# Rescheduling of the start-up group, the opening-group vector steps, the tensor-engine warm-up matmuls, and the order and pacing of the last tiles' finishing work

A Trainium2 kernel in raw Bass, reviewed for correctness before it was run.

## The reference

~~~python
import numpy as np
import jax
import jax.numpy as jnp
def _softmax(x, axis=-1):
    return jax.nn.softmax(x, axis=axis)
def _gelu(x):
    return jax.nn.gelu(x, approximate=True)
def _silu(x):
    return jax.nn.silu(x)
def _sigmoid(x):
    return jax.nn.sigmoid(x)
def _layernorm(x, axis=-1, eps=1e-05):
    m = jnp.mean(x, axis=axis, keepdims=True)
    v = jnp.var(x, axis=axis, keepdims=True)
    return (x - m) / jnp.sqrt(v + eps)
def _scatter_add(tgt, idx, src, axis=0):
    return tgt.at[idx].add(src)
def _segment_sum(src, seg, n):
    return jax.ops.segment_sum(src, seg, n)
kernel_name = 'mk_sandwich_d1_jaxref_r2_2a031b'
def setup_inputs(seed: int=0):
    np.random.seed(seed)
    _w = jnp.asarray
    def _L0_attn_setup():
        import jax, jax.numpy as jnp
        import numpy as np
        NEG = 10000.0
        key = jax.random.key(seed)
        ks = jax.random.split(key, 5)
        B, S, D = (2, 1024, 512)
        std = 1.0 / np.sqrt(D)
        return {'x': jax.random.normal(ks[0], (B, S, D), dtype=jnp.float32), 'Wq': jax.random.normal(ks[1], (D, D), dtype=jnp.float32) * std, 'bq': jnp.zeros((D,), jnp.float32), 'Wk': jax.random.normal(ks[2], (D, D), dtype=jnp.float32) * std, 'bk': jnp.zeros((D,), jnp.float32), 'Wv': jax.random.normal(ks[3], (D, D), dtype=jnp.float32) * std, 'bv': jnp.zeros((D,), jnp.float32), 'Wo': jax.random.normal(ks[4], (D, D), dtype=jnp.float32) * std, 'bo': jnp.zeros((D,), jnp.float32)}
    _L0_attn_in = _L0_attn_setup()
    def _L0_ffn_setup():
        import jax, jax.numpy as jnp
        import numpy as np
        B, L, C1, C2, K, K_IN = (4, 512, 512, 512, 32, 32)
        BN_EPS = 1e-05
        def _gated_bottleneck(x2d, conv_w, conv_b, gamma, beta, lin_w, lin_b):
            n = x2d.shape[0]
            g = conv_w.shape[0]
            xc = jnp.einsum('ngf,gf->ng', x2d.reshape(n, g, 4), conv_w) + conv_b
            mean = jnp.mean(xc, axis=0)
            var = jnp.mean((xc - mean) ** 2, axis=0)
            xn = (xc - mean) * jax.lax.rsqrt(var + BN_EPS) * gamma + beta
            xa = jax.nn.gelu(xn, approximate=False)
            return xa @ lin_w.T + lin_b
        key = jax.random.key(seed)
        ks = jax.random.split(key, 8)
        g = C1 // 4
        w_std = (2.0 / C2) ** 0.5
        lin_std = (1.0 / g) ** 0.5
        return {'x': jax.random.normal(ks[0], (B, L, C1), jnp.float32), 'weight': jax.random.normal(ks[1], (C1, C2), jnp.float32) * w_std, 'bias': jnp.zeros((C2,), jnp.float32), 'so_conv_w': jax.random.normal(ks[2], (g, 4), jnp.float32) * 0.5, 'so_conv_b': jnp.zeros((g,), jnp.float32), 'so_gamma': jnp.ones((g,), jnp.float32), 'so_beta': jnp.zeros((g,), jnp.float32), 'so_lin_w': jax.random.normal(ks[3], (C2, g), jnp.float32) * lin_std, 'so_lin_b': jnp.zeros((C2,), jnp.float32), 'si_conv_w': jax.random.normal(ks[4], (g, 4), jnp.float32) * 0.5, 'si_conv_b': jnp.zeros((g,), jnp.float32), 'si_gamma': jnp.ones((g,), jnp.float32), 'si_beta': jnp.zeros((g,), jnp.float32), 'si_lin_w': jax.random.normal(ks[5], (C1, g), jnp.float32) * lin_std, 'si_lin_b': jnp.zeros((C1,), jnp.float32)}
    _L0_ffn_in = _L0_ffn_setup()
    _d = {'L0_attn_x': _L0_attn_in['x'], 'L0_attn_Wq': _L0_attn_in['Wq'], 'L0_attn_bq': _L0_attn_in['bq'], 'L0_attn_Wk': _L0_attn_in['Wk'], 'L0_attn_bk': _L0_attn_in['bk'], 'L0_attn_Wv': _L0_attn_in['Wv'], 'L0_attn_bv': _L0_attn_in['bv'], 'L0_attn_Wo': _L0_attn_in['Wo'], 'L0_attn_bo': _L0_attn_in['bo'], 'L0_ffn_weight': _L0_ffn_in['weight'], 'L0_ffn_bias': _L0_ffn_in['bias'], 'L0_ffn_so_conv_w': _L0_ffn_in['so_conv_w'], 'L0_ffn_so_conv_b': _L0_ffn_in['so_conv_b'], 'L0_ffn_so_gamma': _L0_ffn_in['so_gamma'], 'L0_ffn_so_beta': _L0_ffn_in['so_beta'], 'L0_ffn_so_lin_w': _L0_ffn_in['so_lin_w'], 'L0_ffn_so_lin_b': _L0_ffn_in['so_lin_b'], 'L0_ffn_si_conv_w': _L0_ffn_in['si_conv_w'], 'L0_ffn_si_conv_b': _L0_ffn_in['si_conv_b'], 'L0_ffn_si_gamma': _L0_ffn_in['si_gamma'], 'L0_ffn_si_beta': _L0_ffn_in['si_beta'], 'L0_ffn_si_lin_w': _L0_ffn_in['si_lin_w'], 'L0_ffn_si_lin_b': _L0_ffn_in['si_lin_b']}
    _x0 = _d['L0_attn_x']
    _d['L0_attn_x'] = jax.random.normal(jax.random.fold_in(jax.random.key(seed), 1), (4, 2048, 512), dtype=_x0.dtype)
    del _x0
    return _d
def reference(L0_attn_x, L0_attn_Wq, L0_attn_bq, L0_attn_Wk, L0_attn_bk, L0_attn_Wv, L0_attn_bv, L0_attn_Wo, L0_attn_bo, L0_ffn_weight, L0_ffn_bias, L0_ffn_so_conv_w, L0_ffn_so_conv_b, L0_ffn_so_gamma, L0_ffn_so_beta, L0_ffn_so_lin_w, L0_ffn_so_lin_b, L0_ffn_si_conv_w, L0_ffn_si_conv_b, L0_ffn_si_gamma, L0_ffn_si_beta, L0_ffn_si_lin_w, L0_ffn_si_lin_b):
    def _L0_attn_ref(x, Wq, bq, Wk, bk, Wv, bv, Wo, bo):
        import jax, jax.numpy as jnp
        import numpy as np
        NEG = 10000.0
        q = jax.nn.relu(x @ Wq + bq)
        k = jax.nn.relu(x @ Wk + bk)
        v = jax.nn.relu(x @ Wv + bv)
        D = q.shape[-1]
        e = jnp.einsum('bqd,bkd->bqk', q, k) / jnp.sqrt(jnp.float32(D))
        S = e.shape[-1]
        causal = (jnp.arange(S)[None, :] > jnp.arange(S)[:, None]).astype(e.dtype)
        e = e - NEG * causal[None, :, :]
        e = jnp.exp(e - jnp.max(e, axis=-1, keepdims=True))
        attn = e / jnp.sum(e, axis=-1, keepdims=True)
        y = jnp.einsum('bqk,bkd->bqd', attn, v)
        return jax.nn.relu(y @ Wo + bo)
    def _L0_ffn_ref(x, weight, bias, so_conv_w, so_conv_b, so_gamma, so_beta, so_lin_w, so_lin_b, si_conv_w, si_conv_b, si_gamma, si_beta, si_lin_w, si_lin_b):
        import jax, jax.numpy as jnp
        import numpy as np
        B, L, C1, C2, K, K_IN = (4, 512, 512, 512, 32, 32)
        BN_EPS = 1e-05
        def _gated_bottleneck(x2d, conv_w, conv_b, gamma, beta, lin_w, lin_b):
            n = x2d.shape[0]
            g = conv_w.shape[0]
            xc = jnp.einsum('ngf,gf->ng', x2d.reshape(n, g, 4), conv_w) + conv_b
            mean = jnp.mean(xc, axis=0)
            var = jnp.mean((xc - mean) ** 2, axis=0)
            xn = (xc - mean) * jax.lax.rsqrt(var + BN_EPS) * gamma + beta
            xa = jax.nn.gelu(xn, approximate=False)
            return xa @ lin_w.T + lin_b
        b, l, c1 = x.shape
        c2 = weight.shape[1]
        x2d = x.reshape(b * l, c1)
        bi = jnp.arange(b)[:, None, None]
        li = jnp.arange(l)[None, :, None]
        score_out = jax.nn.softmax(_gated_bottleneck(x2d, so_conv_w, so_conv_b, so_gamma, so_beta, so_lin_w, so_lin_b).reshape(b, l, c2), axis=-1)
        s_v_out, s_i_out = jax.lax.top_k(score_out, K)
        full = jnp.einsum('blc,co->blo', x, weight)
        out_k = jnp.take_along_axis(full, s_i_out, axis=-1) * s_v_out
        out_branch = jnp.zeros((b, l, c2), x.dtype).at[bi, li, s_i_out].add(out_k)
        score_in = jax.nn.softmax(_gated_bottleneck(x2d, si_conv_w, si_conv_b, si_gamma, si_beta, si_lin_w, si_lin_b).reshape(b, l, c1), axis=-1)
        s_v_in, s_i_in = jax.lax.top_k(score_in, K_IN)
        x_gated = jnp.take_along_axis(x, s_i_in, axis=-1) * s_v_in
        x_sparse = jnp.zeros((b, l, c1), x.dtype).at[bi, li, s_i_in].add(x_gated)
        in_branch = jnp.einsum('blc,co->blo', x_sparse, weight)
        return out_branch + in_branch + bias
    x = L0_attn_x
    x = x + _layernorm(_L0_attn_ref(_layernorm(x, axis=-1), L0_attn_Wq, L0_attn_bq, L0_attn_Wk, L0_attn_bk, L0_attn_Wv, L0_attn_bv, L0_attn_Wo, L0_attn_bo), axis=-1)
    x = x + _layernorm(_L0_ffn_ref(_layernorm(x, axis=-1), L0_ffn_weight, L0_ffn_bias, L0_ffn_so_conv_w, L0_ffn_so_conv_b, L0_ffn_so_gamma, L0_ffn_so_beta, L0_ffn_so_lin_w, L0_ffn_so_lin_b, L0_ffn_si_conv_w, L0_ffn_si_conv_b, L0_ffn_si_gamma, L0_ffn_si_beta, L0_ffn_si_lin_w, L0_ffn_si_lin_b), axis=-1)
    return x
_drawn_inputs = setup_inputs
def setup_inputs(seed=0):
    import zlib
    import numpy as np
    out = dict(_drawn_inputs(seed))
    spreads = {'L0_attn_bq': (0.0, 0.8),
     'L0_attn_bk': (0.0, 0.8),
     'L0_attn_bv': (0.0, 0.1),
     'L0_attn_bo': (0.0, 0.1),
     'L0_ffn_bias': (0.0, 0.1),
     'L0_ffn_so_conv_b': (0.0, 0.8),
     'L0_ffn_so_gamma': (1.0, 0.6),
     'L0_ffn_so_beta': (0.0, 0.8),
     'L0_ffn_so_lin_b': (0.0, 0.8),
     'L0_ffn_si_conv_b': (0.0, 0.8),
     'L0_ffn_si_gamma': (1.0, 0.6),
     'L0_ffn_si_beta': (0.0, 0.8),
     'L0_ffn_si_lin_b': (0.0, 0.8)}
    factors = {'L0_ffn_weight': 3.065,
     'L0_ffn_so_conv_w': 4.731,
     'L0_ffn_so_lin_w': 4.507,
     'L0_ffn_si_conv_w': 4.934,
     'L0_ffn_si_lin_w': 4.665}
    for name, (base, spread) in spreads.items():
        noise = np.random.default_rng([zlib.crc32(name.encode()), seed]).standard_normal(out[name].shape)
        drawn = base * np.exp(spread * noise) if base else spread * noise
        out[name] = jnp.asarray(drawn.astype(out[name].dtype))
    for name, factor in factors.items():
        out[name] = (out[name] * factor).astype(out[name].dtype)
    return out
~~~

## The kernel before

This version passed the check below.

Parts that the change does not touch are left out, as marked.

~~~python
from contextlib import ExitStack
import numpy as np
import concourse.bass as bass
from concourse import mybir
F32 = mybir.dt.float32
F16 = mybir.dt.float16
ALU = mybir.AluOpType
ACT = mybir.ActivationFunctionType
AX = mybir.AxisListType
P = 128
B, S, D = 4, 2048, 512
G = D // 4
C = D // P
TILES = S // P
GROUP = 4
GROUPS = TILES // GROUP
TOPK = 32
EPS = 1e-5
NEG = 10000.0
W_SCALE = 2.0 ** 8
A_SCALE = 2.0 ** 5
P_SCALE = 2.0 ** 13
QKV_DOWN = A_SCALE / (W_SCALE * W_SCALE)
S_SCALE = 1.0 / (A_SCALE * A_SCALE * float(np.sqrt(np.float32(D))))
V_DOWN = 1.0 / W_SCALE
O_GAIN = P_SCALE * A_SCALE
FF_SCALE = W_SCALE * W_SCALE
def chunks_of(t):
    return t // GROUP + 1
NG = B * GROUPS
TS = B * TILES
HALF = 8
HALVES = HALF * (NG + 1) + 5
VQK = ("v", "q", "k")
W_PIECES = ((2, 0, 128), (2, 128, 512), (0, 0, 512), (1, 0, 512), (3, 0, 512))
# ... lines 36 to 41 left out
FIRST = len(VQK) * C
QUARTERS = 7
STAGE = (1, 3, 0, 2)
SLOTS = ((0, 2), (2, 4), (4, 6), (6, 7))
STORED = ((0, 2), (4, 6), (6, 8), (3, 4))
SLOT_OF = (0, 2, 1, 3, 4, 5, 6)
# ... lines 48 to 53 left out
def first_tiles(g):
    return 0 < g <= NG and GROUP * (g - 1) % TILES == 0
def opening(g):
    return 0 < g <= NG and GROUP * (g - 1) % TILES in (0, GROUP)
def split_ahead(g):
    return max((u for u in range(1, g) if not opening(u)), default=None)
def due_late(H, lag, fourth):
    T = due(H, lag)
    if T is not None and T % GROUP < GROUP - 1:
        return T
    T = due(H, fourth)
# ... lines 65 to 140 left out
def layer_block(nc, x, wqkvo, bqkv, bo, ffw, ffb, linw, linb, convw, chan, ident, negid, mask, out):
    ctx = ExitStack()
    with ctx:
        def sem(name):
            return ctx.enter_context(nc.semaphore(name))
        def sig(name, step=1):
            return Count(sem(name), step)
        x1_d = nc.dram_tensor("x1_scratch", [TS, P, D], F32, kind="Internal").ap()
        h2_d = nc.dram_tensor("h2_scratch", [TS, P, D], F32, kind="Internal").ap()
        wc_d = nc.dram_tensor("wc_scratch", [len(VQK), P, 8, 1024], F16, kind="Internal").ap()
        xc_d = nc.dram_tensor("xc_scratch", [TS, P, 2 * P], F32, kind="Internal").ap()
        x_t = x.rearrange("b (t p) d -> (b t) p d", p=P)
        psum = ctx.enter_context(nc.psum_tensor("psum", [P, 8, 512], F32))
        M_BANK = [psum[:, n, :] for n in range(6)]
        Y_BANK = [psum[:, n, :] for n in (6, 7)]
        def keep(name, shape, dt):
            return ctx.enter_context(nc.sbuf_tensor(name, shape, dt))
# ... lines 158 to 164 left out
        with ExitStack() as actx:
            def sa(name, shape, dt):
                return actx.enter_context(nc.sbuf_tensor(name, shape, dt))
# ... lines 168 to 206 left out
        with ExitStack() as bctx:
            def sc(name, shape, dt):
                return bctx.enter_context(nc.sbuf_tensor(name, shape, dt))
# ... lines 210 to 263 left out
        A_BANK, C_BANK, B_BANK = M_BANK[0:3]
        P_BANKS = (A_BANK, C_BANK, B_BANK, A_BANK, C_BANK, A_BANK, B_BANK)
# ... lines 266 to 327 left out
        OWN = TS - GROUP
        SHORT = TS - 2
# ... lines 330 to 374 left out
        LAG_IN, LAG_STAT, LAG_NORM, LAG_OUT = 2, 3, 4, 5
        TOP_STEPS = 2 * (2 * (TOPK // 8) - 1)
# ... lines 377 to 415 left out
        LAST = TS - 1
# ... lines 417 to 422 left out
        L_BANK = [psum[:, n, :] for n in (0, 1)]
        HT_BANK, XT_BANK = psum[:, 2, :], psum[:, 3, :]
        F_BANK, I_BANK = psum[:, 4, :], psum[:, 5, :]
        X_BANKS = psum[:, 6:8, :].rearrange("p b (t r n) -> p (b t) r n", t=2, r=2)
        S_BANK = psum[:, 5, :]
        ct_ps = sig("ct_ps")
        OUT, IN = 0, 1
        PREP = HALF * NG
# ... lines 431 to 434 left out
        with nc.Block() as block:
            @block.sync
            def _(sp):
# ... lines 438 to 443 left out
                def transpose_h(g, *qs):
                    for q in qs:
                        if q < 4 and g > 2:
                            sp.wait_ge(vqk_ps.sem, vqk_ps.at(product_at("k", g - 2, 3 if opening(g - 2) else q)))
                        if q >= 4 and split_ahead(g) is not None:
                            sp.wait_ge(vqk_ps.sem, vqk_ps.at(product_at("k", split_ahead(g), q)))
# ... lines 450 to 519 left out
                def load_x1(n):
                    need(sp, out_ok, n - 8)
                    sp.wait_ge(x1_out[n % 4].sem, x1_out[n % 4].at(n // 4))
                    sp.dma_start(x1[:, n % 8, :], x1_d[n]).then_inc(x1_in[n % 8].sem, 16)
                def store(n):
                    sp.wait_ge(out_ok.sem, out_ok.at(n))
                    sp.dma_start(out[n], zn_of(n)).then_inc(out_st[n % 2].sem, 16)
# ... lines 527 to 549 left out
                for H in range(PREP + 4):
# ... lines 551 to 571 left out
                    if H in (6, 10):
                        store_mixed("v" if H == 6 else "q")
                    if h == 7 and g + 1 < NG and not opening(g + 1):
                        transpose_h(g + 1, 4, 5, 6)
                    if h == 7 and g < NG:
# ... lines 577 to 603 left out
                store_xc(TS - 1)
                store_h2(TS - 1)
                for i in range(TS):
                    if live(i, -2) and i >= 1:
                        load_h2(i + 2)
                    if i % GROUP == 2 and i // GROUP + 2 < TS // GROUP:
                        load_conv(i // GROUP + 2)
                    if i >= 3:
                        load_x1(i)
                    if live(i, LAG_OUT):
                        store(i - LAG_OUT)
                store(LAST - 4)
                store_last(LAST - 1, 0)
                store_last(LAST, 1)
                store(LAST - 3)
                store_last(LAST - 2, 2)
                for s in out_st:
                    sp.wait_ge(s.sem, s.at(TS // 2 - 1))
            @block.tensor
            def _(pe):
                def three(outp, n, total, stat, mov):
                    for k, (a, c) in enumerate(((0, 0), (0, 1), (1, 0))):
                        mm = nc.tensor.matmul(outp, stat(a), mov(c), start=(n == 0 and k == 0),
                                              stop=(n == total - 1 and k == 2))
                    return mm
                def take_m(item):
                    n = m_place[item]
# ... lines 631 to 758 left out
                for H in range(HALVES):
                    for kind, *at in pe_items(H):
                        if kind in VQK:
                            project(kind, *at)
                        elif kind == "products":
                            products(*at)
                        elif kind == "outputs":
                            outputs(*at)
                        elif kind == "vo":
                            values(*at)
                        elif kind == "s":
                            scores(*at)
                        elif kind == "pv":
                            product(*at)
                        else:
                            pilot_mean(*at)
                def conv_columns(k):
# ... lines 776 to 781 left out
                    mm.then_inc(ct_ps.sem, 1)
                def keep_warm(n, bank=F_BANK):
                    for c in range(n):
                        nc.tensor.matmul(bank, fw[:, 0, 0, 0:P], fw[:, 0, c % C, :], start=True, stop=True, skip_group_check=True)
# ... lines 786 to 794 left out
                    for m, ready in ((0, dev_last), (1, sq_last)):
                        pe.wait_ge(ready.sem, ready.at(T - OWN))
                        for s in range(2):
                            mm = add_sum(dev_of(T), m, s, False, T == TS - 1 and m + s == 2)
                    mm.then_inc(sums_ps.sem, 1)
                pe.wait_ge(vo_lo.sem, vo_lo.at(TS - 1))
                pe.wait_ge(s_ev.sem, s_ev.at(chunk_at(TS, 0) - 1))
                pe.wait_ge(lin_in, 16 * 3)
                pe.wait_ge(lin_lo, 1)
                pe.wait_ge(fw_hi, 1)
                earlier_sums()
                for T in range(OWN, TS - 1):
                    tile_sums(T)
                keep_warm(4)
                pe.wait_ge(o_ev.sem, o_ev.at(TS - 1))
                conv_columns(0)
                pe.wait_ge(rsd2_ok.sem, rsd2_ok.at(TS - 1))
                keep_warm(8)
                pe.wait_ge(pr_ok.sem, pr_ok.at(2 * (TS - 1) + 1))
                keep_warm(8)
                tile_sums(TS - 1)
                keep_warm(6)
                def first_logits():
                    for s in range(2):
                        nc.tensor.matmul(L_BANK[s], ones[:], lb[:, s, :], start=True, stop=False)
                    for s in range(2):
                        pe.wait_ge(gelu_ok.sem, gelu_ok.at(s))
                        nc.tensor.matmul(L_BANK[s], xa[:, 0, 0, s, :], lw[:, s, :], start=False, stop=True).then_inc(lg_ps.sem, 1)
                def logits(n):
                    slot, j = (n // GROUP) % 2, n % GROUP
                    pe.wait_ge(gelu_ok.sem, gelu_ok.at(gelu_at(n)))
                    for s in range(2):
# ... lines 827 to 839 left out
                for i in range(LAST):
                    if live(i, -1):
                        logits(i + 1)
                    if i == 1:
                        keep_warm(4, I_BANK)
                    if i and i % GROUP == 0 and i // GROUP + 1 < TS // GROUP:
                        conv_columns(i // GROUP + 1)
# ... lines 847 to 858 left out
                    if i == 0:
                        keep_warm(7, I_BANK)
                    if live(i, 1):
                        pe.wait_ge(xs_ok.sem, xs_ok.at(m))
# ... lines 863 to 892 left out
                expand(L_BANK[1], xsT[:, m % 2], in_ps)
                pe.wait_ge(xs_last, 1)
                transposed(xs[:, i % 2, :], XT_BANK, xT_ps)
                pe.wait_ge(xT_hi.sem, xT_hi.at(i))
# ... lines 897 to 900 left out
            def _(act):
                def weight_hi(n):
# ... lines 903 to 905 left out
                    nc.scalar.activation(dst, w_stage[:, STAGE[w], :, a:b], ACT.Copy, scale=W_SCALE).then_inc(w_hi_ok.sem, 1)
                def mixed_hi(kind):
                    act.wait_ge(mix_ok, 4 * (VQK.index(kind) + 1))
                    nc.scalar.activation(mixed[kind][:, 0], w_stage[:, STAGE["qkv".index(kind)]], ACT.Copy, scale=W_SCALE) \
                        .then_inc(w_hi_ok.sem, 1)
                def hi_rows(j):
                    act.wait_ge(rows_ps.sem, rows_ps.at(j))
                    nc.scalar.activation(hT_first[:, 0, :, P * j:P * (j + 1)], Y_BANK[j % 2].rearrange("p (c n) -> p c n", c=C),
                                         ACT.Copy).then_inc(rows_hi.sem, 1)
                def hi_h(g, *qs):
                    for q in qs:
                        if opening(g) or q in (0, 2, 4):
# ... lines 918 to 923 left out
                        elif g > 1:
                            act.wait_ge(hT_in[n].sem, h_in(g - 1, n))
                        nc.scalar.activation(split_rows(q, 0), quarter(*(divmod(q, 2) if opening(g) else h_place(q))), ACT.Copy).then_inc(h_hi.sem, 1)
                def relu(kind, g, c):
                    n = plain_at(kind, c)
# ... lines 929 to 984 left out
                def hi_vo(g, j):
                    T = GROUP * g + j
# ... lines 987 to 1024 left out
                for H in range(PREP + 4):
# ... lines 1026 to 1031 left out
                    elif kind and opening(g):
# ... lines 1033 to 1042 left out
                        if h == 0:
                            late_norm(H)
                            exponential(s)
                    elif h == 0:
                        if kind:
                            copy_1(kind, g)
# ... lines 1049 to 1054 left out
                        exponential(s)
                    elif h == 1:
                        early = s_tile(H - 1)
                        if kind:
# ... lines 1059 to 1066 left out
                        hi_p(early, rest_of)
                    elif h in (2, 4):
                        if kind:
                            copy_1(kind, g)
# ... lines 1071 to 1078 left out
                        hi_p(s, rest_of)
                    elif h in (3, 5):
                        if kind:
                            hi_12(kind, g)
# ... lines 1083 to 1085 left out
                            hi_21(kind, g)
                            refill(kind, g, 3)
                    elif h == 7:
                        exponential(s)
                        for n, span in ((0, first), (1, rest_of)):
                            hi_vo(*st[n][1:])
                            hi_p(s, span)
                    elif h == 6:
                        for i in st:
                            hi_vo(*i[1:])
                    if H < 2:
                        weight_hi(3 + H)
                    if H in (5, 8, 10):
                        mixed_hi({5: "v", 8: "q", 10: "k"}[H])
                    if due(H, 0) is not None:
                        relu_o(due(H, 0))
                    if h and due_late(H, 1, 2) is not None:
                        normed(due_late(H, 1, 2))
                    if 3 <= h < (6 if opening(g + 1) else 7) and g + 1 < NG:
                        hi_h(g + 1, *((0, 2), (1,), (3,), (4, 5, 6))[h - 3])
                    if due(H, 4) == 0:
                        pilot_out(0)
                    if H == PREP + 1:
                        act.wait_ge(lin_in, 16 * 3)
                        nc.scalar.activation(lb_raw[:], lb_raw[:], ACT.Copy, scale=W_SCALE).then_inc(lb_ok, 1)
                        act.wait_ge(lb_ok, 1)
                        nc.scalar.activation(lb_hi[:], lb_raw[:], ACT.Copy).then_inc(lb_ok, 1)
                    if H == PREP + 3:
                        act.wait_ge(ffw_in, 16 * 2)
                        nc.scalar.activation(fw[:, 0], wstage[:], ACT.Copy, scale=W_SCALE).then_inc(fw_hi, 1)
                def residual_out(T):
                    act.wait_ge(xin_ok.sem, xin_ok.at(T - SHORT))
# ... lines 1118 to 1183 left out
                def moments_last(k):
# ... lines 1185 to 1192 left out
                    nc.scalar.activation(junk[:], z, ACT.Square, bias=zneg[:, k % 4:k % 4 + 1],
                                         accum_out=zsq[:, k % 2:k % 2 + 1]).then_inc(zsq_ok.sem, 1)
                def normal(k):
                    act.wait_ge(zsc_ok.sem, zsc_ok.at(k))
                    if k < TS - 5:
# ... lines 1198 to 1204 left out
                for i in range(LAST):
# ... lines 1206 to 1224 left out
                        moments(i - LAG_STAT)
                    if live(i, LAG_NORM):
                        normal(i - LAG_NORM)
                    if i % GROUP == 1 and i // GROUP + 1 < TS // GROUP:
                        gelu(i // GROUP + 1)
                half(LAST, hT_ps, HT_BANK, h2T[:, LAST % 2, 0], hT_hi)
                full(LAST - 1)
                half(LAST, hm_ps, HT_BANK, h2T[:, LAST % 2, 1], hT_lo)
                half(LAST - 1, xT_ps, XT_BANK, xsT[:, (LAST - 1) % 2, 0], xT_hi)
                half(LAST - 1, xm_ps, XT_BANK, xsT[:, (LAST - 1) % 2, 1], xT_lo)
                moments(LAST - 3)
                normal(LAST - 4)
                half(LAST, xT_ps, XT_BANK, xsT[:, LAST % 2, 0], xT_hi)
                half(LAST, xm_ps, XT_BANK, xsT[:, LAST % 2, 1], xT_lo)
                moments_last(LAST - 2)
                normal(LAST - 3)
                normal(LAST - 2)
            @block.vector
            def _(dve):
                def weight_lo(n):
                    w, a, b = W_PIECES[n]
                    dve.wait_ge(w_hi_ok.sem, w_hi_ok.at(n))
                    dst = w_o[:, :, :, a:b] if w == 3 else w_first[:, :, w, :, a:b]
                    nc.vector.scalar_tensor_tensor(dst[:, 1], w_stage[:, STAGE[w], :, a:b], W_SCALE, dst[:, 0],
                                                   ALU.mult, ALU.subtract).then_inc(w_lo_ok.sem, 1)
                def mixed_lo(kind):
                    dve.wait_ge(w_hi_ok.sem, w_hi_ok.at(5 + VQK.index(kind)))
                    nc.vector.scalar_tensor_tensor(mixed[kind][:, 1], w_stage[:, STAGE["qkv".index(kind)]], W_SCALE, mixed[kind][:, 0],
# ... lines 1253 to 1271 left out
                def lo_vqk(kind, g, c):
# ... lines 1273 to 1275 left out
                    nc.vector.tensor_tensor(dst[:, 1], raw[:, n % 2, :], dst[:, 0], ALU.subtract).then_inc(vqk_lo.sem, 1)
                def lo_output(kind, g, o):
                    dve.wait_ge(vqk_ev.sem, vqk_ev.at(step_at(kind, g, o)))
                    dst = placed(kind, g, *divmod(o, 2))
# ... lines 1280 to 1305 left out
                def lo_vo(g, j):
                    T = GROUP * g + j
# ... lines 1308 to 1340 left out
                def lo_p(T, part):
                    for j in range(chunks(T))[part]:
                        n, w = chunk_at(T, j), width(T, j)
                        dve.wait_ge(p_hi.sem, p_hi.at(n))
                        nc.vector.scalar_tensor_tensor(phl[:, n % 4, w:2 * w], sS[:, T % 2, 512 * j:512 * j + w], P_SCALE,
                                                       phl[:, n % 4, 0:w], ALU.mult, ALU.subtract).then_inc(p_lo.sem, 1)
                def bias_o(T):
                    dve.wait_ge(p_ok.sem, p_ok.at(T))
                    nc.vector.reciprocal(rcp[:, T % 2:T % 2 + 1], ssum[:, T % 3:T % 3 + 1]).then_inc(rcp_ok.sem, 1)
# ... lines 1350 to 1354 left out
                def attention_stats(T):
# ... lines 1356 to 1358 left out
                    nc.vector.bn_aggr(mv2[:, T % 2, :], st2[:]).then_inc(mv2_ok.sem, 1)
                def residual_stats(T):
                    dve.wait_ge(x1_ok.sem, x1_ok.at(T))
                    nc.vector.bn_stats(st3[:], xr[:, T % 4, :]).then_inc(st3_ok.sem, 1)
                    wait_apart(dve, st3_ok, st3_ok.at(T))
                    nc.vector.bn_aggr(mv3[:, T % 2, :], st3[:]).then_inc(mv3_ok.sem, 1)
                def second_rows(T):
                    dve.wait_ge(rs3_ok.sem, rs3_ok.at(T))
                    need(dve, h2_out[T % 2], T // 2 - 1)
                    need(dve, xc_ok, 2 * T - 3)
                    nc.vector.tensor_scalar(hb[:, T % 2, :], xr[:, T % 4, :], mv3[:, T % 2, 0:1], rs3[:, T % 2, 0:1],
                                            ALU.subtract, ALU.mult).then_inc(h2_ok.sem, 1)
                def side(T, r):
                    dve.wait_ge(h2_ok.sem, h2_ok.at(T))
                    need(dve, xc_ok, 2 * T + r - 1)
                    nc.vector.tensor_tensor(prod[:], hb[:, T % 2, :], cw_b[:, r, :], ALU.mult).then_inc(pr_ok.sem, 1)
                    dve.wait_ge(pr_ok.sem, pr_ok.at(2 * T + r))
                    need(dve, xc_out[T % 2], T // 2 - 1)
                    need(dve, csum_ok, T - 2)
                    nc.vector.tensor_reduce(dsq[:, T % 2, 0, P * r:P * (r + 1)], prod[:].rearrange("p (g f) -> p g f", f=4),
                                            AX.X, ALU.add).then_inc(xc_ok.sem, 1)
                def convolution(T):
                    second_rows(T)
                    for r in range(2):
                        side(T, r)
                def residual_in(T):
                    dve.wait_ge(rsd2_ok.sem, rsd2_ok.at(T))
                    dve.wait_ge(xr_in[T % 4].sem, xr_in[T % 4].at(T // 4))
                    nc.vector.scalar_tensor_tensor(xr[:, T % 4, :], ob[:, T % 2, :], rs2[:, T % 2, 0:1], xr[:, T % 4, :],
                                                   ALU.mult, ALU.add).then_inc(xin_ok.sem, 1)
                def shifted_stats(T):
                    dve.wait_ge(xin_ok.sem, xin_ok.at(T - SHORT))
                    nc.vector.bn_stats(st3[:], xr[:, T % 4, :]).then_inc(st3_ok.sem, 1)
                    dve.wait_ge(st3_ok.sem, st3_ok.at(T))
# ... lines 1393 to 1420 left out
                def deviations(T):
                    dve.wait_ge(xc_ok.sem, xc_ok.at(2 * T + 1))
                    nc.vector.tensor_tensor(dev_of(T)[:, 0, :], dev_of(T)[:, 0, :], pilot[:], ALU.subtract).then_inc(dev_last.sem, 1)
                    squares(T)
                def late(H, *steps):
                    for lag, step in steps:
                        if due(H, lag) is not None:
# ... lines 1428 to 1444 left out
                for H in range(PREP + 4):
# ... lines 1446 to 1448 left out
                    if g == 0 and h < 6:
                        for i in st:
                            lo_vqk(*i)
                    elif h == 0 and kind and opening(g):
                        lo_output(kind, g, 0)
                        lo_output(kind, g, 1)
                        score_rows(s)
                        late(H, (2, residual_stats))
                        late(H, (3, convolution))
                    elif h == 1 and kind and opening(g):
                        for o, span in ((2, first), (3, rest_of)):
                            lo_output(kind, g, o)
                            lo_p(s_tile(H - 1), span)
                        late(H, (3, convolution))
                    elif h in (2, 4) and kind and opening(g):
                        score_rows(s)
                        lo_output(kind, g, 0)
                        if h == 2:
                            rest_of_stats(g + 1)
                        late(H, (0, bias_o), (1, attention_stats))
                        lo_p(s, first)
                        lo_output(kind, g, 1)
                        lo_p(s, rest_of)
                        late(H, (2, residual_stats))
                    elif h in (3, 5) and kind and opening(g):
                        late(H, (3, convolution), (1, attention_stats), (2, residual_stats))
                        lo_output(kind, g, 2)
                        late(H, (0, bias_o))
                        lo_output(kind, g, 3)
                    elif h == 0:
                        if kind:
                            sum_11(kind, g)
                            lo_11(kind, g)
                        score_rows(s)
                        late(H, (2, residual_stats))
                        late(H, (3, convolution))
                    elif h == 1:
                        early = s_tile(H - 1)
                        if kind:
# ... lines 1488 to 1494 left out
                        if kind:
                            lo_22(kind, g)
                            lo_21(kind, g)
                        late(H, (3, convolution))
                    elif h == 2:
                        score_rows(s)
                        if kind:
                            sum_11(kind, g)
                        rest_of_stats(g + 1)
                        late(H, (0, bias_o))
                        lo_p(s, first)
                        if kind:
                            lo_11(kind, g)
                        lo_p(s, rest_of)
                    elif h == 4:
                        score_rows(s)
                        if kind:
                            sum_11(kind, g)
                        late(H, (1, attention_stats))
                        lo_p(s, first)
                        if kind:
                            lo_11(kind, g)
                        lo_p(s, rest_of)
                        late(H, (2, residual_stats))
                    elif h in (3, 5):
                        late(H, (3, convolution), (1, attention_stats), (2, residual_stats))
                        if kind:
                            sum_12(kind, g)
                            sum_22(kind, g)
                        if kind:
                            lo_12(kind, g)
                        late(H, (0, bias_o))
                        if kind:
                            sum_21(kind, g)
                            lo_22(kind, g)
                            lo_21(kind, g)
                    elif h == 7:
                        if g == 0:
                            dve.wait_ge(wc_out, 32 * 4 * len(VQK))
                        score_rows(s)
                        lo_vo(*st[0][1:])
                        late(H, (1, attention_stats))
                        lo_p(s, first)
                        lo_vo(*st[1][1:])
                        lo_p(s, rest_of)
                        late(H, (2, residual_stats))
                    elif h == 6:
                        late(H, (3, convolution), (1, attention_stats), (2, residual_stats))
                        lo_vo(*st[0][1:])
                        late(H, (0, bias_o))
                        lo_vo(*st[1][1:])
                    if H == 0:
                        weight_lo(3)
                    if H == 1:
                        weight_lo(4)
                    if H in (5, 9, 11):
                        mixed_lo({5: "v", 9: "q", 11: "k"}[H])
                    if g + 1 < NG:
                        if h == 1:
                            for j in range(2 if g else GROUP):
                                ln_stats(g + 1, j)
                        if h == 2:
                            for j in range(GROUP if g else 2):
                                ln_norm(g + 1, j)
                        if H == 3:
                            for j in range(2, GROUP):
                                ln_norm(1, j)
                    if H == 4:
                        dve.wait_ge(const_in, 16 * 4)
                        nc.vector.tensor_scalar(bo_b[:], bo_b[:], O_GAIN, None, ALU.mult).then_inc(setup_bo, 1)
                        dve.wait_ge(setup_bo, 1)
                        dve.wait_ge(ident_in, 16)
                    if H == PREP + 3:
                        nc.vector.memset(ones[:], -1.0 / W_SCALE)
                        dve.wait_ge(lb_ok, 2)
                        nc.vector.scalar_tensor_tensor(lb[:], lb_hi[:], idn[0:2, 1:2], lb_raw[:], ALU.mult, ALU.subtract) \
                            .then_inc(lin_lo, 1)
                T = TS - 1
                attention_stats(T - 2)
                score_chunk(T, 0)
                residual_stats(T - 3)
                score_chunk(T, 1)
                second_rows(T - 3)
                products(T - 3)
                score_chunk(T, 2)
# ... lines 1580 to 1582 left out
                deviations(T - 3)
                residual_stats(T - 2)
                weight_in_lo(0)
                lo_p(T, first)
                lo_p(T, rest_of)
                second_rows(T - 2)
                products(T - 2)
                groups(T - 2)
                bias_o(T - 1)
                deviations(T - 2)
                attention_stats(T - 1)
# ... lines 1594 to 1598 left out
                groups(T - 1)
                bias_o(T)
                scaled_deviations(T - 1)
                attention_stats(T)
                second_rows(T - 1)
                residual_in(T)
                shifted_stats(T)
                unscaled_products(T)
                groups(T)
                scaled_deviations(T)
                second_rows(T)
                for n, op in enumerate((
                        lambda: nc.vector.tensor_scalar(bn_dev[:], S_BANK[:, 0:2], 1.0, None, ALU.mult),
# ... lines 1612 to 1701 left out
                dve.wait_ge(h2_in[LAST % 4].sem, h2_in[LAST % 4].at(LAST // 4))
                nc.vector.tensor_tensor(xs[:, LAST % 2, :], sel[:, LAST % 2, IN, :], h2[:, LAST % 4, :], ALU.mult).then_inc(xs_last, 1)
                dve.wait_ge(z0_ok.sem, z0_ok.at(LAST - 2))
                dve.wait_ge(rden_ok.sem, rden_ok.at(LAST - 2))
# ... lines 1706 to 1712 left out
                nc.vector.scalar_tensor_tensor(zz[:, k % 8, :], F_BANK, powout[:, k % 4, OUT:OUT + 1],
                                               sel[:, k % 2, OUT, :], ALU.mult, ALU.mult).then_inc(sum_last.sem, 1)
                dve.wait_ge(t1_ok.sem, t1_ok.at(LAST - 1))
                add_bias(LAST - 1)
                dve.wait_ge(sum_last.sem, sum_last.at(1))
# ... lines 1718 to 1729 left out
            def _(pool):
# ... lines 1731 to 1744 left out
                def lo_h(g, q):
                    pool.wait_ge(h_hi.sem, h_hi.at(h_highs(g) + (0, 2, 1, 3, 4, 5, 6)[q]))
                    nc.gpsimd.tensor_tensor(split_rows(q, 1), quarter(*(divmod(q, 2) if opening(g) else h_place(q))), split_rows(q, 0), ALU.subtract).then_inc(h_lo.sem, 1)
                def difference(g, step, dst, a, b):
                    if step == 2:
# ... lines 1750 to 1799 left out
                for H in range(PREP + 4):
# ... lines 1801 to 1809 left out
                    if h == 0 and due(H, 2) is not None:
                        second_scale(due(H, 2))
                    if due(H, 4) is not None and due(H, 4) < OWN:
                        channel_sum(due(H, 4))
                    if H == 2:
                        mix("v", 0, 1)
                    if H in (6, 7):
                        mix("q", H - 6)
                    if H in (8, 9):
                        mix("k", H - 8)
                    if opening(g + 1):
                        if 3 <= h < 6:
                            for q in ((0, 2), (1,), (3,))[h - 3]:
                                lo_h(g + 1, q)
                    elif h == 3 and g + 1 < NG:
                        lo_h(g + 1, 0)
                        lo_h(g + 1, 2)
                        difference(g + 1, 2, (0, 0), (0, 1), (0, 0))
                    elif h == 4 and g + 1 < NG:
                        lo_h(g + 1, 1)
                        difference(g + 1, 4, (0, 1), (1, 1), (0, 1))
                        difference(g + 1, 5, (0, 0), (1, 1), (0, 0))
                    elif h == 5 and g + 1 < NG:
                        lo_h(g + 1, 3)
                        difference(g + 1, 7, (1, 0), (0, 0), (1, 0))
                    elif h == 6 and g + 1 < NG:
                        for q in (4, 5, 6):
                            lo_h(g + 1, q)
# ... lines 1838 to 1854 left out
                def select(k, s):
# ... lines 1856 to 1858 left out
                    else:
                        need(pool, t1_ok, k - 2)
                    nc.gpsimd.tensor_tensor(sel[:, k % 2, s, :], ex[:, k % 4, s, :], rest[:, k % 2, s, :], ALU.subtract) \
                        .then_inc(sel_ok.sem, 1)
# ... lines 1863 to 1867 left out
                def gate_out(k):
                    pool.wait_ge(sel_ok.sem, sel_ok.at(2 * k + 1))
                    pool.wait_ge(tf_ok.sem, tf_ok.at(k))
                    nc.gpsimd.tensor_tensor(zz[:, k % 8, :], zz[:, k % 8, :], sel[:, k % 2, OUT, :], ALU.mult).then_inc(t1_ok.sem, 1)
                def add_offset(k):
                    pool.wait_ge(t1_ok.sem, t1_ok.at(k))
                    nc.gpsimd.tensor_tensor(zz[:, k % 8, :], zz[:, k % 8, :], ffb_b[:], ALU.add).then_inc(z0_ok.sem, 1)
                def add_in_branch(k):
# ... lines 1876 to 1888 left out
                def offset_of(k):
                    pool.wait_ge(rden_ok.sem, rden_ok.at(k + LAG_NORM))
                    nc.gpsimd.tensor_tensor(zbias[:, k % 2:k % 2 + 1], zneg[:, k % 4:k % 4 + 1], powout[:, k % 4, 2:3], ALU.mult) \
                        .then_inc(zsc_ok.sem, 1)
                def finish(k):
                    pool.wait_ge(zn_ok.sem, zn_ok.at(k))
                    pool.wait_ge(x1_in[k % 8].sem, x1_in[k % 8].at(k // 8))
                    nc.gpsimd.tensor_tensor(zn_of(k), zn_of(k), x1[:, k % 8, :], ALU.add).then_inc(out_ok.sem, 1)
                for i in range(LAST):
# ... lines 1898 to 1910 left out
                    if live(i, LAG_OUT):
                        finish(i - LAG_OUT)
                    if live(i, 1):
                        add_offset(i - 1)
                    if live(i, 2):
                        add_in_branch(i - 2)
                def scale_last(n):
                    pool.wait_ge(mv_last.sem, mv_last.at(n))
                    nc.gpsimd.tensor_scalar(zve[:, n:n + 1], zmv[:, n, 1:2], EPS * FF_SCALE * FF_SCALE, None, ALU.add) \
                        .then_inc(ve_last.sem, 1)
                    pool.wait_ge(ve_last.sem, ve_last.at(n))
                    nc.gpsimd.tensor_tensor(zrs[:, n:n + 1], zve[:, n:n + 1], expo[:, 0:1], ALU.pow).then_inc(rs_last.sem, 1)
                select(LAST - 1, IN)
                variance(LAST - 4)
                gate_in(LAST - 1)
                powers(LAST)
                select(LAST - 1, OUT)
                offset_of(LAST - 4)
                gate_out(LAST - 1)
                finish(LAST - 5)
                variance(LAST - 3)
                powers(LAST + 1)
                offset_of(LAST - 3)
                finish(LAST - 4)
                scale_last(0)
                variance(LAST - 2)
                powers(LAST + 2)
                offset_of(LAST - 2)
                scale_last(1)
                finish(LAST - 3)
OUT_ROWS = B * TILES
def kernel(**inputs):
    import concourse.bacc as bacc
    from concourse.bass_utils import run_bass_kernel_spmd
    def a(name):
        return np.asarray(inputs["L0_" + name])
    def rows(v):
        return np.ascontiguousarray(np.broadcast_to(v.reshape(1, -1), (P, v.size)))
    def columns(v):
        return v.reshape(-1, P).T
    ident = np.eye(P, dtype=np.float32)
    negid = (-np.eye(P) / W_SCALE).astype(np.float16)
# ... lines 1953 to 1968 left out
    aps = [nc.dram_tensor(n, v.shape, mybir.dt.from_np(v.dtype), kind="ExternalInput").ap() for n, v in arrays.items()]
    out = nc.dram_tensor("out", [OUT_ROWS, P, D], F32, kind="ExternalOutput").ap()
# ... lines 1971 to 1974 left out
~~~

## The change

The change removes stalls at both ends of the kernel without altering any arithmetic. At the start it delays the normalisation, splitting and weight mixing of the first group so that urgent work runs first, and it splits a convolution step around the output splits in opening groups. It spreads the warm-up matmuls between the batch-norm sums. At the end it normalises and stores tile LAST-3 earlier, and holds back GpSimd additions until VectorE has passed its critical steps, because the two engines share an SBUF port.

~~~diff
--- before.py
+++ after.py
@@ -612,11 +612,11 @@
                         load_x1(i)
                     if live(i, LAG_OUT):
                         store(i - LAG_OUT)
                 store(LAST - 4)
+                store(LAST - 3)
                 store_last(LAST - 1, 0)
                 store_last(LAST, 1)
-                store(LAST - 3)
                 store_last(LAST - 2, 2)
                 for s in out_st:
                     sp.wait_ge(s.sem, s.at(TS // 2 - 1))
             @block.tensor
@@ -803,16 +803,17 @@
                 pe.wait_ge(lin_lo, 1)
                 pe.wait_ge(fw_hi, 1)
                 earlier_sums()
                 for T in range(OWN, TS - 1):
+                    keep_warm(2)
                     tile_sums(T)
-                keep_warm(4)
+                keep_warm(2)
                 pe.wait_ge(o_ev.sem, o_ev.at(TS - 1))
                 conv_columns(0)
                 pe.wait_ge(rsd2_ok.sem, rsd2_ok.at(TS - 1))
-                keep_warm(8)
+                keep_warm(6)
                 pe.wait_ge(pr_ok.sem, pr_ok.at(2 * (TS - 1) + 1))
-                keep_warm(8)
+                keep_warm(6)
                 tile_sums(TS - 1)
                 keep_warm(6)
                 def first_logits():
                     for s in range(2):
@@ -1094,16 +1095,16 @@
                         for i in st:
                             hi_vo(*i[1:])
                     if H < 2:
                         weight_hi(3 + H)
-                    if H in (5, 8, 10):
-                        mixed_hi({5: "v", 8: "q", 10: "k"}[H])
                     if due(H, 0) is not None:
                         relu_o(due(H, 0))
                     if h and due_late(H, 1, 2) is not None:
                         normed(due_late(H, 1, 2))
                     if 3 <= h < (6 if opening(g + 1) else 7) and g + 1 < NG:
-                        hi_h(g + 1, *((0, 2), (1,), (3,), (4, 5, 6))[h - 3])
+                        hi_h(g + 1, *(((0, 2), (1,), (3,), (4, 5, 6)) if g else ((0, 2), (), (1, 3)))[h - 3])
+                    if H in (5, 8, 10):
+                        mixed_hi({5: "v", 8: "q", 10: "k"}[H])
                     if due(H, 4) == 0:
                         pilot_out(0)
                     if H == PREP + 1:
                         act.wait_ge(lin_in, 16 * 3)
@@ -1233,12 +1234,12 @@
                 half(LAST - 1, xT_ps, XT_BANK, xsT[:, (LAST - 1) % 2, 0], xT_hi)
                 half(LAST - 1, xm_ps, XT_BANK, xsT[:, (LAST - 1) % 2, 1], xT_lo)
                 moments(LAST - 3)
                 normal(LAST - 4)
+                normal(LAST - 3)
                 half(LAST, xT_ps, XT_BANK, xsT[:, LAST % 2, 0], xT_hi)
                 half(LAST, xm_ps, XT_BANK, xsT[:, LAST % 2, 1], xT_lo)
                 moments_last(LAST - 2)
-                normal(LAST - 3)
                 normal(LAST - 2)
             @block.vector
             def _(dve):
                 def weight_lo(n):
@@ -1376,8 +1377,12 @@
                     need(dve, xc_out[T % 2], T // 2 - 1)
                     need(dve, csum_ok, T - 2)
                     nc.vector.tensor_reduce(dsq[:, T % 2, 0, P * r:P * (r + 1)], prod[:].rearrange("p (g f) -> p g f", f=4),
                                             AX.X, ALU.add).then_inc(xc_ok.sem, 1)
+                def left_side(T):
+                    side(T, 0)
+                def right_side(T):
+                    side(T, 1)
                 def convolution(T):
                     second_rows(T)
                     for r in range(2):
                         side(T, r)
@@ -1469,9 +1474,15 @@
                         lo_p(s, first)
                         lo_output(kind, g, 1)
                         lo_p(s, rest_of)
                         late(H, (2, residual_stats))
-                    elif h in (3, 5) and kind and opening(g):
+                    elif h == 5 and kind and opening(g):
+                        late(H, (3, second_rows), (3, left_side))
+                        lo_output(kind, g, 2)
+                        late(H, (0, bias_o))
+                        lo_output(kind, g, 3)
+                        late(H, (3, right_side), (2, residual_stats))
+                    elif h == 3 and kind and opening(g):
                         late(H, (3, convolution), (1, attention_stats), (2, residual_stats))
                         lo_output(kind, g, 2)
                         late(H, (0, bias_o))
                         lo_output(kind, g, 3)
@@ -1555,12 +1566,12 @@
                                 ln_stats(g + 1, j)
                         if h == 2:
                             for j in range(GROUP if g else 2):
                                 ln_norm(g + 1, j)
-                        if H == 3:
+                        if H == 4:
                             for j in range(2, GROUP):
                                 ln_norm(1, j)
-                    if H == 4:
+                    if H == 6:
                         dve.wait_ge(const_in, 16 * 4)
                         nc.vector.tensor_scalar(bo_b[:], bo_b[:], O_GAIN, None, ALU.mult).then_inc(setup_bo, 1)
                         dve.wait_ge(setup_bo, 1)
                         dve.wait_ge(ident_in, 16)
@@ -1818,9 +1829,9 @@
                     if H in (8, 9):
                         mix("k", H - 8)
                     if opening(g + 1):
                         if 3 <= h < 6:
-                            for q in ((0, 2), (1,), (3,))[h - 3]:
+                            for q in (((0, 2), (1,), (3,)) if g else ((0, 2), (), (1, 3)))[h - 3]:
                                 lo_h(g + 1, q)
                     elif h == 3 and g + 1 < NG:
                         lo_h(g + 1, 0)
                         lo_h(g + 1, 2)
@@ -1930,15 +1941,17 @@
                 finish(LAST - 5)
                 variance(LAST - 3)
                 powers(LAST + 1)
                 offset_of(LAST - 3)
+                pool.wait_ge(xs_last, 1)
                 finish(LAST - 4)
-                scale_last(0)
+                pool.wait_ge(t1_ok.sem, t1_ok.at(LAST))
+                finish(LAST - 3)
                 variance(LAST - 2)
                 powers(LAST + 2)
                 offset_of(LAST - 2)
+                scale_last(0)
                 scale_last(1)
-                finish(LAST - 3)
 OUT_ROWS = B * TILES
 def kernel(**inputs):
     import concourse.bacc as bacc
     from concourse.bass_utils import run_bass_kernel_spmd
~~~

## The check

The check is the build for the chip, then a run in the instruction-level simulator with its race detector on. The run must end, and the outputs must be finite and agree with the reference within bounds. The ways it can end:

A. it passes
B. a data race: two accesses to the same memory (SBUF, PSUM or DRAM) that nothing orders, a PSUM bank conflict among them
C. a semaphore race: a wait that different increments can meet, or an increment or clear that is not ordered with a wait and can change what the wait sees
D. deadlock or hang: instructions wait on each other for ever, whether the build finds the cycle, the simulator stops, or the run times out
E. NaN or inf turns up in an output or on the way
F. wrong values: finite, but they differ from the reference by more than the check allows
G. a read of memory that was never written or still holds another tile's data, or an access out of bounds
H. the build refuses the kernel: no space, an operand or instruction that the hardware rules do not allow, or a check of the builder such as low-precision accumulation
I. the chip stops the program with an error

## The review, before the run

**Warm-up matmuls.** `keep_warm(2)` now writes F_BANK (bank 4) before `tile_sums(OWN)`. Earlier users of banks 0-5 are scores and projections. PE has already waited for `s_ev.at(chunk_at(TS, 0) - 1)`, `vo_lo.at(TS - 1)` and `fw_hi`. The open sums are in S_BANK (bank 5), so a `start=True` in bank 4 does not clear their bits. Safe.

**First group.** `ln_norm(1, 2..3)` moves from H=3 to H=4. ACT and Pool both move quarter 1 to h=5, keeping the order 0, 2, 1, 3 that `lo_h` assumes with `(0, 2, 1, 3, 4, 5, 6)[q]`. The `h_hi` counts therefore do not change. This fits SP transposing 0 and 2 before 1 and 3, in lines not shown. SLOT_OF and the old ACT order both suggest 0, 2, 1, 3.

**Mixed weights and bo.** `mixed_hi` moves later within the same H, so the `w_hi_ok` order is kept. `bo_b` is scaled at H=6, and the first `bias_o` is due at about H=10. Safe.

**Opening groups, h=5.** The placement of the `late` steps fits lag 0 at h=2, 3, 5, 6 and lag n shifted by n. Lag 1 is then never due at h=5, so dropping `attention_stats` there loses no tile. Lag 3 (`second_rows`, two sides) and lag 2 still run once each. `prod` stays guarded by `need(dve, xc_ok, 2 * T + r - 1)`, and `xc_ok` still rises as 2T, then 2T+1. `xc_ok.at(1)` for tile 0 comes later, which would matter only if PE placed the pilot mean before the H=13 products. `pilot_out(0)` sits at H=14, so this is probably fine.

**Tail, SP and ACT.** `store(LAST-3)` needs `finish(LAST-3)`. `normal(LAST-3)` needs `offset_of(LAST-3)`, whose Pool chain needs `moments(LAST-3)` and `full(LAST-1)`, both earlier on ACT. `out_st` still ends at the same totals. No cycle here.

**Tail, Pool's first hold.** `pool.wait_ge(xs_last, 1)` is met by VectorE's `xs` product for LAST. Nothing visible before that product needs `finish(LAST-4)`. Safe.

**Tail, Pool's second hold: least trusted.** `pool.wait_ge(t1_ok.sem, t1_ok.at(LAST))` needs one `t1_ok` increment per tile, LAST included. `add_offset(k)` waits for `t1_ok.at(k)` after `gate_out(k)`, so `at(n)` means n+1 increments. With TS=64 and LAST=63 the wait asks for 64.

- The only visible increment is in `gate_out`, on Pool.
- The loop runs `i` in `range(LAST)`. Its `add_offset(i - 1)` reaches tile 61, which puts the loop's gates at tiles 0 to 61.
- The tail adds `gate_out(LAST - 1)`, tile 62. The total is 63, which is `at(LAST - 1)`.
- Tile 63 is gated on VectorE by the `scalar_tensor_tensor` from F_BANK. That signals `.then_inc(sum_last.sem, 1)`, not `t1_ok`.
- VectorE itself waits only for `t1_ok.at(LAST - 1)`, then `sum_last.at(1)`. This fits `sum_last` replacing `t1_ok` for the last tile, as `xs_last` replaces `xs_ok`.

Even a later `gate_out` on Pool could not help, because Pool is the engine that is stopped. With `t1_ok` at 63, Pool never issues `finish(LAST-3)`, `variance(LAST-2)` or `scale_last`. SP then hangs in `store(LAST-3)`, ACT in `normal(LAST-2)`, and VectorE without the last tiles' scales. Only an unseen increment of `t1_ok` that is not behind this wait would save it.

**The moved scale_last.** Without that wait the order would hold. VectorE goes on to the LAST-2 sum right after `xs_last`, before it needs `rs_last`, so `variance(LAST-2)` ahead of `scale_last(0)` closes no cycle.

**Numerics.** No operand, dtype or formula changes.

Chances: A 18, B 4, C 3, D 70, E 1, F 2, G 1, H 1, I 0.
Forecast: D

## The result

The version deadlocked.

~~~text
DeadlockException: Deadlock detected!
simulate(): machine quiescent with 7 timeline(s) still parked — deadlock:
  core 0 I-20310: parked on SemWait { wait: SyncWait { sync_type: semaphore, id: 242, ant_name: Some("zsc_ok"), wait_mode: sem_ge_imm, wait_value: Some(62), wait_reg: None }, receive_overhead_ns: 8 }
  core 0 I-2148: parked on SemWait { wait: SyncWait { sync_type: semaphore, id: 244, ant_name: Some("out_ok"), wait_mode: sem_ge_imm, wait_value: Some(61), wait_reg: None }, receive_overhead_ns: 0 }
  core 0 I-28174: parked on SemWait { wait: SyncWait { sync_type: semaphore, id: 250, ant_name: Some("rs_last"), wait_mode: sem_ge_imm, wait_value: Some(1), wait_reg: None }, receive_overhead_ns: 7 }
  core 0 I-28176: parked on DeviceAcquire { device: Engine { engine: DVE, component: WAIT_STAGE }, role: OTHER, parts: DeviceParts { mask: 65535, mode: 0 } }
  core 0 I-31844: parked on SemWait { wait: SyncWait { sync_type: semaphore, id: 233, ant_name: Some("t1_ok"), wait_mode: sem_ge_imm, wait_value: Some(64), wait_reg: None }, receive_overhead_ns: 8 }
  core 0 I-31863: parked on DeviceAcquire { device: Engine { engine: Activation, component: WAIT_STAGE }, role: OTHER, parts: DeviceParts { mask: 65535, mode: 0 } }
  core 0 I-31869: parked on SemWait { wait: SyncWait { sync_type: semaphore, id: 97, ant_name: Some("barrier_Pool_Activation_PE_DVE_SP_release"), wait_mode: sem_ge_imm, wait_value: Some(1), wait_reg: None }, receive_overhead_ns: 12 }
  Core 0: PL is stuck at I-31844 (EventSemaphore, just before kernel.py:1907): t1_ok (Sem233) is 63 and must be >= 64. Everything found on this core that adds to it has run; PL I-31827 (TensorTensor, kernel.py:1882) is the last in program order.
  Core 0: DVE is stuck at I-28174 (TensorScalarPtr, kernel.py:1701): rs_last (Sem250) is 0 and must be >= 1. PL I-31856 (TensorTensor, kernel.py:1933) would add 1, but comes 7 instructions after I-31844, where PL is stuck; 1 more instruction would add to it.
  Core 0: PE is stuck at I-31869 (EventSemaphore, just after kernel.py:626): barrier_Pool_Activation_PE_DVE_SP_release (Sem97) is 0 and must be >= 1. PL I-31876 (EventSemaphore) would add 4, but comes 13 instructions after I-31844, where PL is stuck.
  Core 0: ACT is stuck at I-20310 (Activation, kernel.py:1200): zsc_ok (Sem242) is 61 and must be >= 62. PL I-31852 (TensorTensor, kernel.py:1902) would add 1, but comes 5 instructions after I-31844, where PL is stuck.
[cut]
~~~

## The repair

A later version passed the same check. Against the failing version:

~~~diff
--- before.py
+++ after.py
@@ -1938,19 +1938,19 @@
                 select(LAST - 1, OUT)
                 offset_of(LAST - 4)
                 gate_out(LAST - 1)
                 finish(LAST - 5)
                 variance(LAST - 3)
                 powers(LAST + 1)
                 offset_of(LAST - 3)
                 pool.wait_ge(xs_last, 1)
                 finish(LAST - 4)
-                pool.wait_ge(t1_ok.sem, t1_ok.at(LAST))
+                pool.wait_ge(sum_last.sem, sum_last.at(3))
                 finish(LAST - 3)
                 variance(LAST - 2)
                 powers(LAST + 2)
                 offset_of(LAST - 2)
                 scale_last(0)
                 scale_last(1)
 OUT_ROWS = B * TILES
 def kernel(**inputs):
     import concourse.bacc as bacc
~~~

## Why

The fault is one added line on Pool, between `finish(LAST - 4)` and `finish(LAST - 3)`: `pool.wait_ge(t1_ok.sem, t1_ok.at(LAST))`. It waits for an increment that no instruction in the kernel makes.

**The count.** `TS = B * TILES` is 64, and `LAST = TS - 1` is 63. The tool reports the wait value as 64, so `at(63)` means 64 increments, one for each of tiles 0 to 63.

The shown increment of `t1_ok` is in `gate_out`, on Pool. Inside the loop `for i in range(LAST)`, `add_offset(i - 1)` reaches tile 61 at most, and it waits for `t1_ok.at(k)`. The loop's gates therefore cover tiles 0 to 61, which is 62 increments. The tail adds `gate_out(LAST - 1)`, tile 62, which makes 63.

Tile 63 is, by elimination, gated elsewhere: the line that sets `k` is left out, but Pool gates every earlier tile. VectorE multiplies F_BANK into `zz` with a `scalar_tensor_tensor` that ends in `.then_inc(sum_last.sem, 1)`. The tool agrees: "t1_ok (Sem233) is 63 and must be >= 64. Everything found on this core that adds to it has run". The last adder it names is a Pool TensorTensor, which fits `gate_out(LAST - 1)`.

**How the others stop.** In Pool's code order the wait comes first. After it come `finish(LAST - 3)`, `variance(LAST - 2)`, `powers(LAST + 2)`, `offset_of(LAST - 2)`, `scale_last(0)`, `scale_last(1)`, and then the closing barrier. Pool waits on nobody's pending work. The rest wait on Pool:

- SP is parked on `out_ok` at 61, which is `at(60)`, the wait of `store(LAST - 3)`. `finish(LAST - 3)` would raise it.
- ACT is parked on `zsc_ok` at 62, which is `at(61)`, the wait of `normal(LAST - 2)`. `offset_of(LAST - 2)` would raise it, and the tool places that 5 instructions after the stuck one.
- VectorE is parked on `rs_last` at 1. `scale_last(0)` would raise it, 7 instructions after.
- PE has run its work and waits at the closing barrier, whose release Pool would give 13 instructions after.

This is a missing increment rather than a cycle of waits.

**The repair.** One line changes, to `pool.wait_ge(sum_last.sem, sum_last.at(3))`. It keeps the hold but takes a semaphore that the last tiles do raise. By the same rule `at(3)` asks for four increments. The passing run shows that all four come without anything Pool does behind the wait. This is a cure: Pool can go on and the parked signals follow.

The hold is not what orders the data of `finish`, which has its own waits on `zn_ok` and `x1_in`. The version before the change had no such hold and passed, though with another tail order. Deleting the line might also have passed (not run).

The rest of the change stands untouched in the passing version, so it is not the cause. That covers the `keep_warm` counts, the first group's order, the opening-group steps, the moved `normal` and `store`, the moved `scale_last` calls and `pool.wait_ge(xs_last, 1)`.

**Not settled.** Only one of the `sum_last` increments is in the printed code. Which step the fourth marks, and whether the hold saves time, no run above shows.

## On a chip

The wait would hang a chip as well, because no instruction shown by the code or found by the tool makes the 64th increment, and the outputs queued behind it would never be written. The Trainium skill's "Debugging Trainium Hangs" names an unsatisfiable semaphore wait as a cause of kernel hangs and describes the execution timeout that follows. No chip run is shown.

## The review in hindsight

The review was right in both letter and line. The deciding step was to count increments for the semaphore of the new wait instead of assuming one per tile. It put the loop's gates at tiles 0 to 61, added `gate_out(LAST - 1)`, and reached 63 against 64. It then found that tile 63 signals "`.then_inc(sum_last.sem, 1)`, not `t1_ok`".

A second step supported the count. VectorE's own wait stops at `t1_ok.at(LAST - 1)` and moves to `sum_last.at(1)`, which suggests that the last tile leaves the regular semaphore.

The review also named the parked places the tool later listed for SP, ACT and VectorE: `store(LAST-3)`, `normal(LAST-2)` and the missing scales. It left open an increment of `t1_ok` in the lines left out. The tool's "Everything found on this core that adds to it has run" closes that.

Its judgement that the other moves were safe, some marked only as probable, is borne out by the passing version, which keeps them all. No real flaw shows.

## What to carry to other kernels

When a wait is added on a per-tile semaphore, count its increments over the loop and the tail, and compare the total with the wait value at the last index. A peeled last tile may signal through its own semaphore, as with `sum_last` here, and then the regular count ends one short. A wait added only for pacing can hang a kernel as surely as one that orders data. Everything after it on that engine, the signals other engines need included, stops with it.
